# A change to a kernel

A Trainium2 kernel in raw Bass. Each change is traced through the code before it is run; then its result is given, and at the end why.

## The inputs

From the reference program:

~~~python
kernel_name = 'mk_gps_d2_gnn_r64_6ef481'
~~~

The reference program's inputs, by name, type and shape:

~~~text
x: float32 [128, 512]
src: int32 [2048]
dst: int32 [2048]
edge_weight: float32 [2048]
L0_gnn_W_gcn: float32 [2, 512, 512]
L0_gnn_b_gcn: float32 [2, 512]
L0_gnn_W_mlp: float32 [2, 512, 512]
L0_gnn_b_mlp: float32 [2, 512]
L0_mix_Wq: float32 [512, 512]
L0_mix_Wkv: float32 [1024, 512]
L0_ffn_Wg: float32 [512, 8]
L0_ffn_W1: float32 [8, 512, 1024]
L0_ffn_b1: float32 [8, 1024]
L0_ffn_W2: float32 [8, 1024, 512]
L0_ffn_b2: float32 [8, 512]
L1_gnn_W: float32 [512, 512]
L1_gnn_b: float32 [512]
L1_gnn_diffusion_weights: float32 [4]
L1_mix_W_qkv: float32 [512, 1536]
L1_mix_W_out: float32 [512, 512]
L1_mix_b_out: float32 [512]
L1_ffn_gate_w: float32 [512, 16]
L1_ffn_routing_bias: float32 [16]
L1_ffn_w1: float32 [16, 512, 1365]
L1_ffn_w2: float32 [16, 512, 1365]
L1_ffn_w3: float32 [16, 1365, 512]
L1_ffn_sw1: float32 [512, 1365]
L1_ffn_sw2: float32 [512, 1365]
L1_ffn_sw3: float32 [1365, 512]
~~~

## The kernel

This version passes the check below. Parts that the changes do not touch are left out, as marked.

~~~python
import numpy as np
import concourse.bass as bass
from concourse import mybir
ALU = mybir.AluOpType
ACT = mybir.ActivationFunctionType
AX_X = mybir.AxisListType.X
F32 = mybir.dt.float32
F32R = mybir.dt.float32r
I32 = mybir.dt.int32
P = 128
D = 512
KT = D // P
EDGES = 2048
ET = EDGES // P
EQ = 4
HEADS = 8
DH = D // HEADS
PAIRS = HEADS // 2
PW = 2 * (DH + 1)
E0 = 8
F0 = 1024
TOP0 = max(P * 2 // E0, 1)
EG = P // TOP0
GROUPS = E0 // EG
# ... lines 25 to 28 left out
NE = E1 + 1
CHUNK = [(0, 512), (512, 512), (1024, F1 - 1024)]
NC = len(CHUNK)
FT = -(-F1 // P)
JOIN = 3
JOINED = NE // JOIN * JOIN - (NE % JOIN == 0) * JOIN
assert NE - JOINED == 2
ALONE = JOIN
CARRY = [F1 * j // P * P for j in range(1, JOIN)]
CARRY = [0] + [F1 * j - c for j, c in zip(range(1, JOIN), CARRY)] + [0]
TILES = [(F1 + CARRY[j]) // P for j in range(JOIN - 1)] + [-(-(F1 + CARRY[JOIN - 1]) // P), FT]
LAST_ROWS = [P] * (JOIN - 1) + [F1 + CARRY[JOIN - 1] - (TILES[JOIN - 1] - 1) * P, F1 - (FT - 1) * P]
H_COLS = max(FT * P, F1 + max(CARRY))
DOWN = [[(0, 3), (3, 3), (6, 3), (9, n - 9)] for n in TILES]
HT_CHUNK = [[(0, 4), (4, 4), (8, n - 8)] for n in TILES]
W3_UNITS = len(DOWN[0])
UNITS = 2 * KT + W3_UNITS
SLOTS = 5
EARLY = 2
SMALL = (3 * ET, 2 * KT, 4, KT * E0, KT * E1, E1)
SETS = 2 * GROUPS * CHUNKS0
PAIRS_N = 6
SLOT = 3 * D
LN_EPS = 1e-5
ATT_EPS = 1e-6
LEAK = 0.01
TINY = 1e-37
LAST_EXPERTS = [slice(0, EG // 2), slice(EG // 2, EG)]
HALF = [slice(0, D // 2), slice(D // 2, D)]
HALF_T = [slice(0, KT // 2), slice(KT // 2, KT)]
def even(n):
    return n + n % 2
def up32(n):
    return -(-n // 32) * 32
def gps_kernel(nc, x, small_in, gcn_w, mlp_w, mlp_b, wq0, wk0, wv0, w1_0, b1_0, w2_0, b2_0,
               gnn_w, gnn_b, wq1, wk1, wv1, wout, bout, w1, w2, sw1, sw2, w3, out):
    base = up32(nc.sbuf_base)
    size_set = KT * EG * D * 4
    at_d = base + SLOTS * size_set + 32
    size_w = KT * D * 4
    size_pair = 2 * SLOT * 4
    def slot_at(i):
        return base + size_set * i
    def place(name, shape, dt, at):
        return nc.alloc_sbuf_tensor_at(name, shape, dt, offset=at)
    class Cursor:
        def __init__(self, at):
            self.at = at
        def __call__(self, name, shape, dt=F32):
            t = place(name, shape, dt, self.at)
            self.at += up32(int(np.prod(shape[1:])) * 4)
            return t
# ... lines 81 to 96 left out
    wk1_sb = c("wk1_sb", [P, KT, D])
# ... lines 98 to 117 left out
    x3 = x0
    xn = d("xn", [P, D])
    xnT = d("xnT", [P, KT, P])
    at_xT = d.at
    xT_hi = d("xT_hi", [P, KT, P], F32R)
    xT_lo = d("xT_lo", [P, KT, P], F32R)
# ... lines 124 to 127 left out
    ident = d("ident", [P, P])
# ... lines 129 to 138 left out
    def part(i):
        return small_sb[:, sum(SMALL[:i]):sum(SMALL[:i + 1])]
# ... lines 141 to 160 left out
    sums_first, x1_sum, unit_sum, mean2 = sums[:, 0:2], sums[:, 0:1], sums[:, 2:5], sums[:, 5:6]
    x1_total, minus_mean3, x3_squares = sums[:, 1:2], sums[:, 6:7], sums[:, 7:8]
# ... lines 163 to 204 left out
    ps = nc.alloc_psum_tensor("ps", [P, 8, 512], F32)
    def bank(i):
        return ps[:, i, :]
    def tiles(i):
        return ps[:, i, :].rearrange("p (t n) -> p t n", t=KT)
    def row_of(i):
        return ps[:, i:i + NC, :].rearrange("p b n -> p (b n)")[:, 0:F1]
    def half_tiles(i, b):
        return ps[:, i + b, HALF[0]].rearrange("p (t n) -> p t n", t=KT // 2)
    def half_bank(i):
        return ps[:, i, HALF[0]]
    x2_ps = [half_bank(4), half_bank(7)]
    unit_1_ps = [half_bank(2), half_bank(3)]
    wout_halves = [ps[:, 2, 0:1 + D // 2], half_bank(6)]
    x_halves = [ps[:, i, HALF[0]].rearrange("p (t n) -> p t n", t=KT // 2) for i in (0, 6)]
    mix_halves = [ps[:, i, HALF[0]].rearrange("p (t n) -> p t n", t=KT // 2) for i in (0, 7)]
    mean2_ps = ps[:, 5, 0:2]
    GATE = slice(even(F1), even(F1) + E1)
    gate1_out = ps[:, 2, even(F1) - 2 * D:even(F1) - 2 * D + E1]
    def both_halves(i):
        return ps[:, i:i + 2, HALF[0]].rearrange("p b (t n) -> p b t n", t=KT // 2)
    last_halves = [half_bank(7), half_bank(0)]
    def poly_bank(k):
        return bank(6 - k % 2)[:, 3 * P:4 * P]
    def sem(name):
        return nc.alloc_semaphore(name)
    ld_x, ld_small, ld_rows = sem("ld_x"), sem("ld_small"), sem("ld_rows")
# ... lines 232 to 244 left out
    xn_ready, xnT_ps, xnT_ready = sem("xn_ready"), sem("xnT_ps"), sem("xnT_ready")
# ... lines 246 to 248 left out
    q_ps, k_ps, v_ps = sem("q_ps"), sem("k_ps"), sem("v_ps")
# ... lines 250 to 267 left out
    x_hi_ready, x_lo_ready = sem("x_hi_ready"), sem("x_lo_ready")
# ... lines 269 to 273 left out
    N_CONSTS = 7
    RANK_STEPS = 4
    def row(v):
        return v.rearrange("(a n) -> a n", a=1)
    def set_no(g, r, w):
        return 2 * CHUNKS0 * g + CHUNKS0 * w + r
    def loads_of(n):
        return 16 * (n // SLOTS + 1)
    def used_of(n, t):
        return KT * n + t + 1
    def kind_of(e):
        return e % JOIN if e < JOINED else ALONE
    def unit_w1(e, k):
        return k if isinstance(e, int) and e == 0 else UNITS * e - KT + k
    def unit_w2(e, k):
        if isinstance(e, int) and e == 0:
            return unit_w1(0, KT + k)
        if isinstance(e, int) and e == NE - 1:
            return unit_w1(e, KT + 1 + k)
        return UNITS * e - KT + 2 * KT + k
    def unit_w3(e, u):
        if isinstance(e, int) and e == NE - 2:
            return unit_w1(NE - 1, KT if u == 0 else 2 * KT + u)
        if isinstance(e, int) and e == NE - 1:
            return unit_w1(e, 3 * KT + u)
        return UNITS * e + UNITS + u
    def pair_of_w1(e, k):
        return (k if isinstance(e, int) and e == 0 else k - KT) % PAIRS_N
    def pair_of_w2(e, k):
        if isinstance(e, int) and e in (0, NE - 1):
            return pair_of_w1(e, unit_w2(e, k) - unit_w1(e, 0))
        return (k + KT) % PAIRS_N
    def pair_of_w3(e, u):
        if isinstance(e, int) and e >= NE - 2:
            return pair_of_w1(NE - 1, unit_w3(e, u) - unit_w1(NE - 1, 0))
        return u % PAIRS_N
    block = nc.Block()
    with block as blk:
# ... lines 312 to 321 left out
            def load_set(g, r, w, t):
                slot = set_no(g, r, w) % SLOTS
                source = (w1_0, w2_0)[w]
                if set_no(g, r, w) == SETS - 1 and t == KT - 1:
                    for own, landed in zip(LAST_EXPERTS, (ld_set[slot][t], ld_last_experts)):
                        sp.dma_start(w_set[slot][:, t, own], source[g, r, :, t, own]).then_inc(landed, 16)
                    return
                sp.dma_start(w_set[slot][:, t], source[g, r, :, t]).then_inc(ld_set[slot][t], 16)
# ... lines 330 to 355 left out
            def load_up(raw, landed, w, k):
                sp.dma_start(raw[k][:], w[P * k:P * k + P, :]).then_inc(landed[k], 16)
# ... lines 358 to 365 left out
            def load_down(e, u, kind):
                t0, n = DOWN[kind][u]
                w = w3[bass.ds(e, 1)].rearrange("a p t n -> (a p) t n")
                sp.dma_start(w3_raw[u][:, 0:n], w[:, t0:t0 + n]).then_inc(ld_down[u], 16)
            def one(w, i):
                return w[bass.ds(i, 1)].rearrange("a r n -> (a r) n")
            def next_w1(e):
                for k in range(KT):
                    sp.wait_ge(lo_ready, unit_w1(e - 1, k) + 1)
                    load_up(w1_raw, ld_up[0], one(w1, e - 1), k)
            def next_w2(e):
                for k in range(KT):
                    sp.wait_ge(lo_ready, unit_w2(e - 1, k) + 1)
                    load_up(w2_raw, ld_up[1], one(w2, e - 1), k)
            def next_w3(e, kind):
                for u in range(W3_UNITS):
                    sp.wait_ge(lo_ready, unit_w3(e - 1, u) + 1)
                    load_down(e, u, kind)
# ... lines 384 to 415 left out
        def _(pool):
            pg = nc.gpsimd
            n = [0]
            def then(ins):
                n[0] += 1
                ins.then_inc(pool_seq, 1)
                pool.wait_ge(pool_seq, n[0])
# ... lines 423 to 438 left out
            def rsqrt_var(l):
                pool.wait_ge(var_ready, l + 1)
                pg.tensor_tensor(rstd[:], var_eps[:], neg_half[:], ALU.pow).then_inc(rstd_ready, 1)
# ... lines 442 to 447 left out
            def clear_pads(pairs):
                for i in pairs:
                    pg.memset(s_hi[i][:, F1:even(F1)].bitcast(F32), 0.0).then_inc(pads, 1)
                    pg.memset(s_lo[i][:, F1:even(F1)].bitcast(F32), 0.0).then_inc(pads, 1)
# ... lines 452 to 454 left out
            for k in range(KT):
                hi, lo = s_hi[pair_of_w1(0, k)][:, GATE], s_lo[pair_of_w1(0, k)][:, GATE]
                pg.tensor_copy(hi, gate1_w[:, k]).then_inc(gate_parts, 1)
                pool.wait_ge(gate_parts, 2 * k + 1)
                pg.tensor_tensor(lo, gate1_w[:, k], hi.bitcast(F32), ALU.subtract).then_inc(gate_parts, 1)
            pool.wait_ge(q_ps, 2)
            clear_pads(range(4, 5))
# ... lines 462 to 465 left out
        def _(act):
# ... lines 467 to 472 left out
            def copy_xnT(l, i):
                act.wait_ge(xnT_ps, l + 1)
                a.copy(xnT[:], tiles(i)).then_inc(xnT_ready, 1)
            def exp_q(l):
                act.wait_ge(negq_ready, l + 1)
                a.activation(neg_q[:], neg_q[:], ACT.Exp).then_inc(expq_ready, 1)
            def exp_k(l):
                act.wait_ge(negk_ready, l + 1)
                a.activation(neg_k[:], neg_k[:], ACT.Exp).then_inc(expk_ready, 1)
            def copy_v(l):
                act.wait_ge(v_ps, l + 1)
                v_in = bank(4).rearrange("p (h v) -> p h v", h=HEADS)
                if l == 0:
                    a.copy(v_aug[:, :, 0:DH], v_in).then_inc(v_ready, 1)
                else:
                    act.wait_ge(rstd_ready, 3)
                    a.activation(v_aug[:, :, 0:DH], v_in, ACT.Copy, scale=rstd[:]).then_inc(v_ready, 1)
            def copy_ah(i):
                act.wait_ge(ah_ps, i + 1)
                a.copy(ahT[:], tiles(1)).then_inc(ah_ready, 1)
            def leaked(layer):
                act.wait_ge(mlp_ps, layer + 1)
                a.mul(leak[:], bank(0), LEAK).then_inc(leak_ready, 1)
            copy_xnT(0, 0)
            act.wait_ge(y_ps, 1)
            a.copy(y[:], bank(1)).then_inc(y_ready, 1)
            exp_k(0)
            exp_q(0)
# ... lines 501 to 504 left out
            copy_xnT(1, 0)
            act.wait_ge(xn_ready, 2)
            act.dma_start(gnn_b_row[:], row(gnn_b)).then_inc(ld_gnn_b, 16)
            act.wait_ge(max0_ready, 1)
# ... lines 509 to 511 left out
                for r in range(CHUNKS0):
                    act.wait_ge(ffn_used, used_of(set_no(g, r, 0), KT - 1))
                    if CHUNKS0 * g + r > 0:
                        act.wait_ge(midT_ps, CHUNKS0 * g + r)
                    a.activation(mid[:], bank(3 + CHUNKS0 * g + r), ACT.Gelu).then_inc(mid_ready, 1)
                if g == 0:
                    act.wait_ge(ffn_used, used_of(set_no(g, 1, 1), KT - 1))
                    a.activation(unit_out[:], bank(2), ACT.Copy, accum_out=unit_sum[:, 0:1]).then_inc(unit_ready, 1)
            for b in range(2):
                act.wait_ge(unit_ps, b + 1)
                a.activation(unit_out[:, HALF[b]], unit_1_ps[b], ACT.Copy,
                             accum_out=unit_sum[:, 1 + b:2 + b]).then_inc(unit_ready, 1)
            for b in range(2):
                act.wait_ge(xnT_ps, 3 + b)
                a.copy(xnT[:, HALF_T[b]], x_halves[b]).then_inc(xnT_ready, 1)
            act.wait_ge(var_ready, 3)
            for b in range(2):
                a.copy(x2[:, HALF[b]], x2_ps[b]).then_inc(x2_ready, 1)
            def hi_up(g, pair, raw, landed, e):
                act.wait_ge(landed, 16 * (e + 1))
                if not (isinstance(g, int) and g < PAIRS_N):
                    act.wait_ge(used, g - PAIRS_N + 1)
                a.copy(s_hi[pair][:, 0:F1], raw[:]).then_inc(hi_ready, 1)
            def hi_w1(e, k):
                hi_up(unit_w1(e, k), pair_of_w1(e, k), w1_raw[k], ld_up[0][k], e)
            def hi_w2(e, k):
                hi_up(unit_w2(e, k), pair_of_w2(e, k), w2_raw[k], ld_up[1][k], e)
            def hi_w3(e, u, kind):
                n = DOWN[kind][u][1]
                act.wait_ge(ld_down[u], 16 * (e + 1))
                act.wait_ge(used, unit_w3(e, u) - PAIRS_N + 1)
                a.copy(s_hi[pair_of_w3(e, u)][:, 0:n * D], w3_raw[u][:, 0:n].rearrange("p t n -> p (t n)")).then_inc(hi_ready, 1)
            def silu(e):
                act.wait_ge(used, unit_w1(e, KT - 1) + 1)
                if not (isinstance(e, int) and e == 0):
                    act.wait_ge(h_ready, e)
                else:
                    act.wait_ge(rstd_ready, 4)
                a.activation(act_a[:], row_of(0), ACT.Silu, scale=rstd[:]).then_inc(act_ready, 1)
            def hT_to_hi(e, c, kind):
                act.wait_ge(hT_ps, NC * e + c + 1)
                t0, n = HT_CHUNK[kind][c]
                a.copy(hT_hi[:, t0:t0 + n], tiles(NC + c)[:, 0:n]).then_inc(hT_hi_ready, 1)
            exp_k(1)
            hi_w1(0, 0)
            copy_v(1)
            hi_w1(0, 1)
            act.wait_ge(zT_ps, 1)
            a.copy(zT[:], tiles(0)).then_inc(zT_ready, 1)
            exp_q(1)
            act.wait_ge(ld_wout, 16)
            for k in range(KT):
                if k > 1:
                    act.wait_ge(wout_sum_ready, k - 1)
                a.activation((xn, gnn)[k % 2][:], wout_sb[:, k, 2:2 + D], ACT.Copy, accum_out=wout_sum[:, k]).then_inc(wout_sum_ready, 1)
            for b in range(2):
                act.wait_ge(mixT_ps, 1 + b)
                a.copy(mixT[:, HALF_T[b]], mix_halves[b]).then_inc(mixT_ready, 1)
                if b == 0:
                    hi_w1(0, 2)
            act.wait_ge(x1_ready, 1)
            act.wait_ge(wout_sum_ready, KT)
            a.activation(xn[:], x1[:], ACT.Copy, accum_out=x1_total).then_inc(x1_total_ready, 1)
            hi_w1(0, 3)
            for b in range(2):
                act.wait_ge(xnT_ps, 5 + b)
                a.copy(xT_hi[:, HALF_T[b]], half_tiles(3, b)).then_inc(x_hi_ready, 1)
            act.wait_ge(xn_ready, 6)
            act.wait_ge(x1_total_ready, 1)
            a.activation(xn[:], x3[:], ACT.Square, scale=D ** -0.5, accum_out=x3_squares).then_inc(squares_ready, 1)
            act.wait_ge(q_ps, 2)
            act.wait_ge(k_ps, 2)
            hi_w2(0, 0)
            act.wait_ge(v_ps, 2)
            act.wait_ge(gnn1_ps, 1)
            hi_w2(0, 1)
            hi_w2(0, 2)
            hi_w2(0, 3)
            act.wait_ge(negmax1_ready, 1)
            a.activation(weights1[:, 1:1 + E1], logits1[:], ACT.Exp, bias=small[:, 0:1]).then_inc(exp1_ready, 1)
# ... lines 592 to 628 left out
            def last_hT_to_hi(c, u):
                act.wait_ge(used, unit_w3(last - 1, u) + 1)
                hT_to_hi(last, c, ALONE)
# ... lines 632 to 639 left out
        def _(dve):
            v = nc.vector
            n_seq = [0]
            def then(ins):
                n_seq[0] += 1
                ins.then_inc(seq, 1)
                dve.wait_ge(seq, n_seq[0])
            def variance(x_in):
                then(v.bn_stats(stats[:, 0:6], x_in))
                then(v.bn_aggr(mean_var[:], stats[:, 0:6]))
                v.tensor_scalar(var_eps[:], mean_var[:, 1:2], LN_EPS, None, ALU.add).then_inc(var_ready, 1)
            def normalise(l, x_in):
                dve.wait_ge(rstd_ready, l + 1)
                v.tensor_scalar(xn[:], x_in, mean_var[:, 0:1], rstd[:], ALU.subtract, ALU.mult).then_inc(xn_ready, 1)
            def layernorm(l, x_in):
                variance(x_in)
                normalise(l, x_in)
            def half_stats(x_in, b):
                then(v.bn_stats(stats[:, 6 * b:6 * b + 6], x_in))
            def halves_variance(x_in):
                for b in range(2):
                    half_stats(x_in[b], b)
                then(v.bn_aggr(mean_var[:], stats[:]))
                v.tensor_scalar(var_eps[:], mean_var[:, 1:2], LN_EPS, None, ALU.add).then_inc(var_ready, 1)
            def scale_xT():
                dve.wait_ge(scale_ps, 1)
                dve.wait_ge(xnT_ready, 4)
                v.tensor_tensor(xsT[:], xnT[:], bank(2)[:, 0:P].unsqueeze(1).to_broadcast([P, KT, P]),
                                ALU.mult).then_inc(xsT_ready, 1)
            def scaled_keys():
                dve.wait_ge(k_ps, 2)
                v.tensor_scalar(neg_k[:], bank(3), rstd[:], 0.0, ALU.mult, ALU.min).then_inc(negk_ready, 1)
                then(v.tensor_scalar(k_phi[:], bank(3), rstd[:], 0.0, ALU.mult, ALU.max))
                scale_xT()
                dve.wait_ge(expk_ready, 2)
                v.tensor_tensor(k_phi[:], k_phi[:], neg_k[:], ALU.add).then_inc(kphi_ready, 1)
            def negative(ready, i, neg, done):
                dve.wait_ge(*ready)
                v.tensor_scalar(neg[:], bank(i), 0.0, None, ALU.min).then_inc(done, 1)
            def phi(z, ready, i, neg, done):
                dve.wait_ge(*ready)
                v.scalar_tensor_tensor(z, bank(i), 0.0, neg[:], ALU.max, ALU.add).then_inc(done, 1)
            def negative_q(l):
                negative((q_ps, l + 1), 2, neg_q, negq_ready)
            def phi_q(l):
                phi(q_phi[:].rearrange("p a n -> p (a n)"), (expq_ready, l + 1), 2, neg_q, qphi_ready)
            def negative_k(l):
                negative((k_ps, l + 1), 3, neg_k, negk_ready)
            def phi_k(l):
                phi(k_phi[:], (expk_ready, l + 1), 3, neg_k, kphi_ready)
            def keep_diagonal(l):
                dve.wait_ge(kv_ps, l + 1)
                kv = ps[:, 5:7, 0:2 * PW].rearrange("p b (i c) -> p b i c", i=2)
                own = kv_diag[:].rearrange("p (b i) c -> p b i c", i=2)
                for half in range(2):
                    rows, cols = slice(DH * half, DH * half + DH), slice(PW // 2 * half, PW // 2 * half + PW // 2)
                    last = v.tensor_copy(own[rows, :, :, cols], kv[rows, :, :, cols])
                last.then_inc(kv_ready, 1)
            def attended(l):
                dve.wait_ge(att_ps, l + 1)
                o = ps[:, 3:5, 0:2 * PW].rearrange("p b (h c) -> p b h c", h=HEADS // 2)
                r = recip[:].rearrange("p (b h) -> p b h", b=2)
                then(v.tensor_scalar(r, o[:, :, :, DH], ATT_EPS, None, ALU.add))
                then(v.reciprocal(recip[:], recip[:]))
                v.tensor_tensor(mix[:].rearrange("p (b h c) -> p b h c", b=2, c=DH), o[:, :, :, 0:DH],
                                r.unsqueeze(3).to_broadcast([P, 2, HEADS // 2, DH]), ALU.mult).then_inc(mix_ready, 1)
            def attended_half(b):
                dve.wait_ge(att_ps, 2 + b)
                o = ps[:, 3 + b, 0:2 * PW].rearrange("p (h c) -> p h c", h=HEADS // 2)
                r = recip[:, HEADS // 2 * b:HEADS // 2 * b + HEADS // 2]
                then(v.tensor_scalar(r, o[:, :, DH], ATT_EPS, None, ALU.add))
                then(v.reciprocal(r, r))
                v.tensor_tensor(mix[:, HALF[b]].rearrange("p (h c) -> p h c", c=DH), o[:, :, 0:DH],
                                r.unsqueeze(2).to_broadcast([P, HEADS // 2, DH]), ALU.mult).then_inc(mix_ready, 1)
            def leaky(layer):
                dve.wait_ge(leak_ready, layer + 1)
                v.tensor_tensor(gnn[:], bank(0), leak[:], ALU.max).then_inc(gnn_ready, 1)
            def gcn_bias(layer):
                dve.wait_ge(gcn_ps, layer + 1)
                v.tensor_tensor(gcnT[:], tiles(7), gcn_bT_sb[:, layer].unsqueeze(2).to_broadcast([P, KT, P]),
                                ALU.add).then_inc(gcn_ready, 1)
            def lo_up(g, pair, raw):
                dve.wait_ge(hi_ready, g + 1)
                v.tensor_tensor(s_lo[pair][:, 0:F1], raw[:], s_hi[pair][:, 0:F1].bitcast(F32), ALU.subtract).then_inc(lo_ready, 1)
            def lo_w1(e, k):
                lo_up(unit_w1(e, k), pair_of_w1(e, k), w1_raw[k])
            def lo_w2(e, k):
                lo_up(unit_w2(e, k), pair_of_w2(e, k), w2_raw[k])
            def lo_w3(e, u, kind):
                n = DOWN[kind][u][1] * D
                dve.wait_ge(hi_ready, unit_w3(e, u) + 1)
                pair = pair_of_w3(e, u)
                v.tensor_tensor(s_lo[pair][:, 0:n], w3_raw[u][:, 0:n // D].rearrange("p t n -> p (t n)"),
                                s_hi[pair][:, 0:n].bitcast(F32), ALU.subtract).then_inc(lo_ready, 1)
            def fill_attention():
                v.memset(kv_diag[:], 0.0)
                v.memset(v_aug[:, :, DH:DH + 1], 1.0)
# ... lines 737 to 748 left out
                def of_edge(t):
                    return t[:, EQ * q:EQ * q + EQ].bitcast(F32).unsqueeze(2).to_broadcast([P, EQ, P])
# ... lines 751 to 765 left out
            then(v.tensor_tensor(deg[:, 2:3], deg[:, 1:2], deg[:, 3:4], ALU.mult))
            v.tensor_scalar(adj1[:], adj1[:], deg[:, 2:3], None, ALU.mult).then_inc(adj1_ready, 1)
            negative_k(0)
            dve.wait_ge(adjT_ps, 1)
            v.tensor_scalar(adjT[:], bank(5)[:, 0:P], deg[:, 2:3], None, ALU.mult)
            v.tensor_tensor(cnt[:, 1], bank(5)[:, P:2 * P], cnt[:, 0], ALU.add).then_inc(adjT_ready, 1)
            def power(k):
                dve.wait_ge(poly_ps, k)
                v.tensor_copy(poly_a[:, k], poly_bank(k)).then_inc(poly_ready, 1)
                dve.wait_ge(poly_ready, k + 1)
                then(v.scalar_tensor_tensor(polyT[:], poly_a[:, k], diff_w[:, k:k + 1], polyT[:], ALU.mult, ALU.add))
# ... lines 777 to 784 left out
            then(v.reciprocal(small[:, 5:6], small[:, 4:5]))
            v.tensor_scalar(poly_a[:, 0], cnt[:, 1], small[:, 5:6], None, ALU.mult).then_inc(poly_ready, 1)
            then(v.tensor_scalar(polyT[:], ident[:], diff_w[:, 0:1], None, ALU.mult))
            phi_q(0)
# ... lines 789 to 793 left out
            dve.wait_ge(poly_ps, 3)
            v.scalar_tensor_tensor(polyT[:], poly_bank(3), diff_w[:, 3:4], polyT[:], ALU.mult, ALU.add).then_inc(poly_ready, 1)
            attended(0)
            dve.wait_ge(mix_ready, 1)
# ... lines 798 to 803 left out
            then(v.reduce_max(small[:, 2:3], bank(1)[:, 0:E0], AX_X))
            v.tensor_scalar(small[:, 0:1], small[:, 2:3], -1.0, None, ALU.mult).then_inc(max0_ready, 1)
            dve.wait_ge(exp0_ready, 1)
            then(v.reciprocal(small[:, 3:4], small[:, 1:2]))
            v.tensor_scalar(probs0[:], probs0[:], small[:, 3:4], None, ALU.mult).then_inc(probs_ready, 1)
            dve.wait_ge(probs_bc, 1)
            def choose(g):
# ... lines 811 to 820 left out
                v.tensor_tensor(hot_gate[g][:], hot_tok[g][:], own.unsqueeze(2).to_broadcast([P, EG, TOP0]),
                                ALU.mult).then_inc(hot_gate_ready, 1)
            def copy_exT(g):
                dve.wait_ge(gather_ps, g + 1)
                v.tensor_copy(exT[g][:], tiles(1)).then_inc(exT_ready, 1)
            def copy_scatter(g):
                dve.wait_ge(gateT_ps, g + 1)
                v.tensor_copy(scatter[g][:], bank(1)[:, 0:P]).then_inc(scatter_ready, 1)
            def copy_midT(g, r):
                dve.wait_ge(midT_ps, CHUNKS0 * g + r + 1)
                v.tensor_copy(midT[r][:], tiles(0)).then_inc(midT_ready, 1)
            choose(0)
            v.memset(sums_first[:, 1:2], 0.0)
            v.tensor_scalar(x1_sum, mean_var[:, 0:1], float(D), None, ALU.mult)
            copy_exT(0)
            choose(1)
            copy_scatter(0)
            copy_midT(0, 0)
            copy_exT(1)
            copy_midT(0, 1)
            copy_scatter(1)
            dve.wait_ge(poly_sums_ps, 1)
            v.tensor_copy(poly_sums, bank(1)[0:1, 0:P]).then_inc(poly_sums_ready, 1)
            copy_midT(1, 0)
            copy_midT(1, 1)
            dve.wait_ge(mean2_ps_ready, 1)
            then(v.tensor_scalar(mean2, mean2_ps[:, 0:1], mean2_ps[:, 1:2], 1.0 / D, ALU.add, ALU.mult))
            for b in range(2):
                dve.wait_ge(ffn0_ps, b + 1)
                v.tensor_scalar(xn[:, HALF[b]], x2_ps[b], mean2, None, ALU.subtract).then_inc(xn_ready, 1)
            halves_variance(x2_ps)
            fill_attention()
            dve.wait_ge(rstd_ready, 3)
            v.tensor_scalar(scaled_polyT, polyT[:], rstd[:], None, ALU.mult).then_inc(scaled_poly_ready, 1)
            scaled_keys()
            lo_w1(0, 0)
            lo_w1(0, 1)
            keep_diagonal(1)
            negative_q(1)
            phi_q(1)
            dve.wait_ge(x2_ready, 2)
            dve.wait_ge(ld_l1_rows, 16)
            then(v.tensor_tensor(x1[:], x2[:], bout_all[:], ALU.add))
            attended_half(0)
            attended_half(1)
            dve.wait_ge(gnn1_ps, 1)
            v.scalar_tensor_tensor(x1[:], bank(1), 0.0, x1[:], ALU.max, ALU.add).then_inc(x1_ready, 1)
            dve.wait_ge(x1_ready, 1)
            lo_w1(0, 2)
            dve.wait_ge(x1_total_ready, 1)
            dve.wait_ge(wout_ps, 1)
            then(v.tensor_tensor(minus_mean3, wout_halves[0][:, 0:1], x1_total, ALU.add))
            then(v.tensor_scalar(minus_mean3, minus_mean3, -1.0 / D, None, ALU.mult))
            for b in range(2):
                dve.wait_ge(wout_ps, b + 1)
                v.scalar_tensor_tensor(x3[:, HALF[b]], wout_halves[b][:, 1 - b:1 - b + D // 2], minus_mean3, x1[:, HALF[b]],
                                       ALU.add, ALU.add).then_inc(xn_ready, 1)
            v.memset(h[:, F1:even(H_COLS)], 0.0)
            for b in range(2):
                dve.wait_ge(x_hi_ready, b + 1)
                v.tensor_tensor(xT_lo[:, HALF_T[b]], half_tiles(3, b), xT_hi[:, HALF_T[b]].bitcast(F32),
                                ALU.subtract).then_inc(x_lo_ready, 1)
            lo_w1(0, 3)
            dve.wait_ge(squares_ready, 1)
            v.tensor_scalar(var_eps[:], x3_squares, LN_EPS, None, ALU.add).then_inc(var_ready, 1)
            def gated(e, kind, carries):
                dve.wait_ge(act_ready, e + 1)
                dve.wait_ge(used, unit_w2(e, KT - 1) + 1)
                if not (isinstance(e, int) and e == 0):
                    dve.wait_ge(hT_ps, NC * e)
                at = CARRY[kind]
                if at:
                    left = TILES[kind - 1] * P
                    v.tensor_copy(h[:, 0:at], h[:, left:left + at]).then_inc(carry_ready, 1)
                    dve.wait_ge(carry_ready, carries)
                v.scalar_tensor_tensor(h[:, at:at + F1], act_a[:], weights1[:, bass.ds(e, 1)], row_of(NC),
                                       ALU.mult, ALU.mult).then_inc(h_ready, 1)
            def hT_to_lo(e, c, kind):
                dve.wait_ge(hT_hi_ready, NC * e + c + 1)
                t0, n = HT_CHUNK[kind][c]
                v.tensor_tensor(hT_lo[:, t0:t0 + n], tiles(NC + c)[:, 0:n], hT_hi[:, t0:t0 + n].bitcast(F32),
                                ALU.subtract).then_inc(hT_lo_ready, 1)
            def router_max():
                dve.wait_ge(used, unit_w1(0, KT - 1) + 1)
                dve.wait_ge(rstd_ready, 4)
                v.tensor_copy(weights1[:, 0:1], rstd[:])
                then(v.scalar_tensor_tensor(logits1[:], gate1_out, rstd[:], gate1_b, ALU.mult, ALU.add))
                then(v.reduce_max(small[:, 2:3], logits1[:], AX_X))
                v.tensor_scalar(small[:, 0:1], small[:, 2:3], -1.0, None, ALU.mult).then_inc(negmax1_ready, 1)
            def router():
                other = logits1[:].unsqueeze(1).to_broadcast([P, E1, E1])
# ... lines 912 to 948 left out
            def carries_by(e):
                return e // JOIN * (JOIN - 1) + e % JOIN
# ... lines 951 to 980 left out
            for b in range(2):
                dve.wait_ge(last_ps, b + 1)
                v.tensor_tensor(xn[:, HALF[b]], last_halves[b], x3[:, HALF[b]], ALU.add).then_inc(out_ready, 1)
        @blk.tensor
        def _(pe):
            t_ = nc.tensor
            mm = t_.matmul
            def transpose_x(l, i):
                pe.wait_ge(xn_ready, l + 1)
                for k in range(KT):
                    last = t_.transpose(tiles(i)[:, k], xn[:, P * k:P * k + P], ident[:])
                last.then_inc(xnT_ps, 1)
            def transpose_halves(l, rows, to):
                for b in range(2):
                    pe.wait_ge(xn_ready, 2 * l - 1 + b)
                    for k in range(KT // 2):
                        at = P * (KT // 2 * b + k)
                        last = t_.transpose(to[b][:, k], rows[:, at:at + P], ident[:])
                    last.then_inc(xnT_ps, 1)
            def project_q(w, rows, ms=range(KT)):
                for m in ms:
                    for k in range(KT):
                        last = mm(tiles(2)[:, m], w[:, k, P * m:P * m + P], rows[:, k], start=(k == 0), stop=(k == KT - 1))
                if KT - 1 in ms:
                    last.then_inc(q_ps, 1)
            def project_kv(i, done, w, ks=range(KT)):
                for k in ks:
                    last = mm(bank(i), xnT[:, k], w[:, k], start=(k == 0), stop=(k == KT - 1))
                if KT - 1 in ks:
                    last.then_inc(done, 1)
            def keys_values(l):
                pe.wait_ge(kphi_ready, l + 1)
                pe.wait_ge(v_ready, l + 1)
                for p in range(PAIRS):
                    last = mm(ps[:, 5 + p // 2, PW * (p % 2):PW * (p % 2) + PW], k_phi[:, P * p:P * p + P],
                              v_aug[:, 2 * p:2 * p + 2].rearrange("p h c -> p (h c)"), start=True, stop=True)
                last.then_inc(kv_ps, 1)
            def attend(l):
                pe.wait_ge(kv_ready, l + 1)
                pe.wait_ge(qphi_ready, l + 1)
                for p in range(PAIRS):
                    last = mm(ps[:, 3 + p // 2, PW * (p % 2):PW * (p % 2) + PW], q_phi[:, p], kv_diag[:, p], start=True, stop=True)
                    if l == 1 and p == PAIRS // 2 - 1:
                        last.then_inc(att_ps, 1)
                last.then_inc(att_ps, 1)
            def neighbours(rows, i, done, adj=adjT):
                for k in range(KT):
                    last = mm(tiles(i)[:, k], rows[:, P * k:P * k + P], adj[:], start=True, stop=True)
                last.then_inc(done, 1)
            def count_edges(q):
                pe.wait_ge(hot_ready, q + 1)
                for t in range(EQ):
                    last = mm(bank(7)[:, 0:3 * P], hot_src[q % 2][:, t], hot_dst[q % 2][:, t].rearrange("p a n -> p (a n)"),
                              start=(q == 0 and t == 0), stop=(q == ET // EQ - 1 and t == EQ - 1))
                last.then_inc(hot_used, 1)
            def power(k):
                pe.wait_ge(poly_ready, k)
                if k == 1:
                    last = t_.transpose(poly_bank(1), poly_a[:, 0], ident[:])
                else:
                    last = mm(poly_bank(k), poly_a[:, 0], poly_a[:, k - 1], start=True, stop=True)
                last.then_inc(poly_ps, 1)
            def gcn_product():
                pe.wait_ge(ld_gcn[1], 16)
                pe.wait_ge(ah_ready, 1)
                pe.wait_ge(gcn_ready, 1)
                for m in range(KT):
                    for k in range(KT):
                        last = mm(tiles(7)[:, m], gcn1_sb[:, k, P * m:P * m + P], ahT[:, k], start=(k == 0), stop=(k == KT - 1))
                last.then_inc(gcn_ps, 1)
            def mlp_bias(layer):
                mm(bank(0), ones[0:1, :], mlp_b_row[:, layer], start=True, stop=False)
            def mlp_product(layer):
                pe.wait_ge(ld_mlp[layer], 16)
                pe.wait_ge(gcn_ready, layer + 1)
                for k in range(KT):
                    last = mm(bank(0), gcnT[:, k], mlp_w_sb[layer][:, k], start=False, stop=(k == KT - 1))
                last.then_inc(mlp_ps, 1)
            def bias1(g, r):
                mm(bank(3 + CHUNKS0 * g + r), group_rows[:, g], b1_rows[r][:], start=True, stop=True)
            def bias2(g):
                if g == 0:
                    mm(bank(2), group_rows[:, g], b2_rows[:], start=True, stop=True)
                    return
                for b in range(2):
                    mm(unit_1_ps[b], group_rows[:, g], b2_rows[:, HALF[b]], start=True, stop=True)
            def keep_warm(steps, i):
                for _ in range(steps):
                    mm(tiles(i), ident[:], ones[:].unsqueeze(1).to_broadcast([P, KT, P]), start=True, stop=True)
            def keep_warm_briefly(steps, i):
                for _ in range(steps):
                    mm(tiles(i)[:, 0], ident[:], ones[:], start=True, stop=True)
# ... lines 1073 to 1076 left out
            keep_warm_briefly(2, 7)
            pe.wait_ge(xnT_ready, 1)
            pe.wait_ge(ld_k, 16)
            project_kv(3, k_ps, wk0_sb, range(2))
# ... lines 1081 to 1129 left out
            def gather(g):
                pe.wait_ge(tok_ready, g + 1)
                for k in range(KT):
                    last = mm(tiles(1)[:, k], xn[:, P * k:P * k + P], hot_tok[g][:].rearrange("p j t -> p (j t)"),
                              start=True, stop=True)
                last.then_inc(gather_ps, 1)
            def transpose_gate(g):
                pe.wait_ge(hot_gate_ready, g + 1)
                pe.wait_ge(exT_ready, g + 1)
                t_.transpose(bank(1)[:, 0:P], hot_gate[g][:].rearrange("p j t -> p (j t)"), ident[:]).then_inc(gateT_ps, 1)
            def ffn_up(g, r, t):
                n = set_no(g, r, 0)
                pe.wait_ge(ld_set[n % SLOTS][t], loads_of(n))
                for j in range(EG):
                    own = slice(TOP0 * j, TOP0 * j + TOP0)
                    last = mm(bank(3 + CHUNKS0 * g + r)[own], exT[g][:, t, own], w_set[n % SLOTS][:, t, j], start=False, stop=True,
                              skip_group_check=True)
                last.then_inc(ffn_used, 1)
            def transpose_mid(g, r):
                pe.wait_ge(mid_ready, CHUNKS0 * g + r + 1)
                if CHUNKS0 * g + r > 0:
                    pe.wait_ge(midT_ready, CHUNKS0 * g + r)
                for k in range(KT):
                    last = t_.transpose(tiles(0)[:, k], mid[:, P * k:P * k + P], ident[:])
                last.then_inc(midT_ps, 1)
            def ffn_down(g, r, t):
                n = set_no(g, r, 1)
                pe.wait_ge(ld_set[n % SLOTS][t], loads_of(n))
                for j in range(EG):
                    own = slice(TOP0 * j, TOP0 * j + TOP0)
                    last = mm(bank(2)[own], midT[r][:, t, own], w_set[n % SLOTS][:, t, j], start=False, stop=True,
                              skip_group_check=True)
                last.then_inc(ffn_used, 1)
# ... lines 1163 to 1166 left out
                def experts(b, js):
                    for j in js:
                        own = slice(TOP0 * j, TOP0 * j + TOP0)
                        last = mm(unit_1_ps[b][own], midT[r][:, t, own], w_set[n % SLOTS][:, t, j, HALF[b]], start=False, stop=True,
                                  skip_group_check=True)
                    return last
# ... lines 1173 to 1182 left out
            def scatter_first():
                pe.wait_ge(scatter_ready, 1)
                for b in range(2):
                    mm(x2_ps[b], ident[:], x1[:, HALF[b]], start=True, stop=True)
                    pe.wait_ge(unit_ready, 1)
                    mm(x2_ps[b], scatter[0][:], unit_out[:, HALF[b]], start=False, stop=True, skip_group_check=True)
            def mean_of_x1_and_first():
                mm(mean2_ps, ident[:], sums_first, start=True, stop=True)
                mm(mean2_ps[:, 0:1], scatter[0][:], unit_sum[:, 0:1], start=False, stop=True, skip_group_check=True)
            def scatter_last(b):
                mm(x2_ps[b], scatter[1][:], unit_out[:, HALF[b]], start=False, stop=True, skip_group_check=True).then_inc(ffn0_ps, 1)
            def mean_of_last():
                mm(mean2_ps, scatter[1][:], unit_sum[:, 1:3], start=False, stop=True, skip_group_check=True).then_inc(mean2_ps_ready, 1)
# ... lines 1196 to 1238 left out
            for t in range(KT - 1):
                ffn_down_halves(1, t)
                if t < KT - 2:
                    keep_warm(1, 1)
            pe.wait_ge(ld_gnn_b, 16)
            mm(bank(1), poly_sums, gnn_b_row[:], start=True, stop=False)
            ffn_down_halves(1, KT - 1)
            pe.wait_ge(unit_ready, 2)
            scatter_last(0)
            pe.wait_ge(unit_ready, 3)
            mean_of_last()
            scatter_last(1)
            transpose_halves(2, xn, x_halves)
            pe.wait_ge(ld_k, 32)
            for b in range(2):
                pe.wait_ge(xnT_ready, 3 + b)
                project_kv(3, k_ps, wk1_sb, range(2 * b, 2 * b + 2))
            pe.wait_ge(rstd_ready, 3)
            t_.transpose(bank(2)[:, 0:P], rstd[:].to_broadcast([P, P]), ident[:]).then_inc(scale_ps, 1)
            pe.wait_ge(ld_v, 32)
            pe.wait_ge(x2_ready, 2)
            project_kv(4, v_ps, wv1_sb)
            pe.wait_ge(scaled_poly_ready, 1)
            neighbours(xn, 0, zT_ps, scaled_polyT)
            pe.wait_ge(ld_q, 32)
            pe.wait_ge(xsT_ready, 1)
            project_q(wq1_sb, xsT, range(KT // 2))
            keys_values(1)
            project_q(wq1_sb, xsT, range(KT // 2, KT))
            def diffused(ks, cols=slice(0, D)):
                for k in ks:
                    last = mm(bank(1)[:, cols], zT[:, k], gnn_w_sb[:, k, cols], start=False, stop=(k == KT - 1 and cols == HALF[1]))
                return last
# ... lines 1272 to 1276 left out
            def transpose_mix(b):
                pe.wait_ge(mix_ready, 2 + b)
                for k in range(KT // 2):
                    at = P * (KT // 2 * b + k)
                    last = t_.transpose(mix_halves[b][:, k], mix[:, at:at + P], ident[:])
                last.then_inc(mixT_ps, 1)
            def project_out(b, ks):
                cols = (slice(1, 2 + D // 2), slice(2 + D // 2, 2 + D))[b]
                for k in ks:
                    last = mm(wout_halves[b], mixT[:, k], wout_sb[:, k, cols], start=(k == 0), stop=(k == KT - 1))
                if KT - 1 in ks:
                    last.then_inc(wout_ps, 1)
            transpose_mix(0)
            diffused(range(3, KT), HALF[1]).then_inc(gnn1_ps, 1)
            pe.wait_ge(ld_wout, 16)
            pe.wait_ge(wout_sum_ready, KT)
            pe.wait_ge(mixT_ready, 1)
            project_out(0, range(2))
            transpose_mix(1)
            project_out(1, range(2))
            pe.wait_ge(mixT_ready, 2)
            project_out(0, range(2, KT))
            project_out(1, range(2, KT))
            transpose_halves(3, x3, [half_tiles(3, b) for b in range(2)])
            def up(g, pair, i, k):
                pe.wait_ge(lo_ready, g + 1)
                if isinstance(g, int) and g == 2:
                    pe.wait_ge(x_hi_ready, 2)
                hi, lo = s_hi[pair], s_lo[pair]
                last_cols = E1 if isinstance(g, int) and g < KT else 0
                chunks = [(c0, even(n) + (last_cols if c0 + n == F1 else 0)) for c0, n in CHUNK]
                for c0, n in chunks:
                    for w in (hi, lo):
                        mm(bank(i + c0 // D)[:, 0:n], xT_hi[:, k], w[:, c0:c0 + n], start=(k == 0 and w is hi), stop=False)
                if isinstance(g, int) and g in (0, 2):
                    pe.wait_ge(x_lo_ready, g // 2 + 1)
                for c0, n in chunks:
                    last = mm(bank(i + c0 // D)[:, 0:n], xT_lo[:, k], hi[:, c0:c0 + n], start=False, stop=(k == KT - 1))
                last.then_inc(used, 1)
            def up_w1(e, k):
                if k == 0 and not (isinstance(e, int) and e == 0):
                    pe.wait_ge(act_ready, e)
                up(unit_w1(e, k), pair_of_w1(e, k), 0, k)
            def up_w2(e, k):
                if k == 0 and not (isinstance(e, int) and e == 0):
                    pe.wait_ge(hT_lo_ready, NC * e)
                up(unit_w2(e, k), pair_of_w2(e, k), NC, k)
            def transpose_h(e, c, kind):
                pe.wait_ge(h_ready, e + 1)
                t0, n = HT_CHUNK[kind][c]
                for t in range(n):
                    last = t_.transpose(tiles(NC + c)[:, t], h[:, P * (t0 + t):P * (t0 + t) + P], ident[:])
                last.then_inc(hT_ps, 1)
# ... lines 1330 to 1344 left out
            pe.wait_ge(gate_parts, 2 * KT)
            pe.wait_ge(x_hi_ready, 1)
            for k in range(KT):
                up_w1(0, k)
            for k in range(KT):
                up_w2(0, k)
            def body(e, kind):
                up_w1(e, 0)
                up_w1(e, 1)
                transpose_h(e - 1, 0, kind)
                up_w1(e, 2)
                transpose_h(e - 1, 1, kind)
                up_w1(e, 3)
                transpose_h(e - 1, 2, kind)
                for u in range(W3_UNITS):
                    down(e - 1, u, kind)
                for k in range(KT):
                    up_w2(e, k)
# ... lines 1363 to 1399 left out
def by_tile(w):
    return np.ascontiguousarray(w.reshape(-1, P, w.shape[-1]).transpose(1, 0, 2))
def down_rows(ws):
    full = np.zeros((NE, FT * P, D), ws[0].dtype)
    for e0 in range(0, JOINED, JOIN):
        rows = np.concatenate(ws[e0:e0 + JOIN])
        first = 0
        for j in range(JOIN):
            own = rows[first:first + TILES[j] * P]
            full[e0 + j, :len(own)] = own
            first += TILES[j] * P
    for e in range(JOINED, NE):
        full[e, :F1] = ws[e]
    return full.reshape(NE, FT, P, D).swapaxes(1, 2)
def laid_out(i):
# ... lines 1415 to 1419 left out
    small += [i["L0_gnn_b_gcn"].reshape(2 * KT, P).T, np.tile(i["L1_gnn_diffusion_weights"], (P, 1))]
    small += [by_tile(i[k]).reshape(P, -1) for k in ("L0_ffn_Wg", "L1_ffn_gate_w")]
    small += [np.tile(i["L1_ffn_routing_bias"], (P, 1))]
# ... lines 1423 to 1435 left out
def kernel(**inputs):
# ... lines 1437 to 1440 left out
    for name, laid in laid_out({k: np.asarray(v) for k, v in inputs.items()}).items():
        a = np.ascontiguousarray(laid)
        arrays[f"in_{name}"] = a
        args.append(nc.dram_tensor(f"in_{name}", a.shape, mybir.dt.from_np(a.dtype), kind="ExternalInput").ap())
    args.append(nc.dram_tensor("out_x", (P, D), F32, kind="ExternalOutput").ap())
# ... lines 1446 to 1449 left out
~~~

## The check

Each version is built for the chip and then run in the instruction-level simulator with its race detector on. The run must end, and the outputs must be finite and agree with the reference within bounds. A version can fail by a data race, a semaphore race, a deadlock, NaN or inf, wrong values, a read of memory that it has not written, or a refusal by the build. The simulator fills memory that was never written with NaN and refuses most reads of bytes that still belong to an earlier tile. The race detector takes semaphore waits and drains, with what follows from them, as order. Queue order serves between TensorE's matmuls and transposes, except in the row-tile case below; on another engine it does not order a compute instruction's write after an earlier compute instruction's read, whatever the distance. It also counts as data races, when nothing orders them, two engines on one PSUM bank and 32-partition quadrant, reads included; two matmuls from different row tiles of one tiling mode into one bank and quadrant; and two Pool instructions in which different Q7 cores both read or both write the same 16 partitions, the cores being counted from each operand's start partition. A wait on an engine's compute instruction covers its earlier compute instructions. Most reads of SBUF or PSUM bytes last written under another tensor's name are refused, padding included.

## Change 1, to the kernel above

~~~diff
--- before.py
+++ after.py
@@ -56,6 +56,7 @@
 LAST_EXPERTS = [slice(0, EG // 2), slice(EG // 2, EG)]
 HALF = [slice(0, D // 2), slice(D // 2, D)]
 HALF_T = [slice(0, KT // 2), slice(KT // 2, KT)]
+FIRST = [(0, slice(0, 1)), (0, slice(1, 2)), (1, slice(2, 4))]
 def even(n):
     return n + n % 2
 def up32(n):
@@ -216,7 +217,7 @@
     x2_ps = [half_bank(4), half_bank(7)]
     unit_1_ps = [half_bank(2), half_bank(3)]
     wout_halves = [ps[:, 2, 0:1 + D // 2], half_bank(6)]
-    x_halves = [ps[:, i, HALF[0]].rearrange("p (t n) -> p t n", t=KT // 2) for i in (0, 6)]
+    x_parts, x3_parts = ([tiles(i)[:, 0:n] for i, n in zip(banks, (1, 1, 2))] for banks in ((0, 2, 6), (3, 5, 4)))
     mix_halves = [ps[:, i, HALF[0]].rearrange("p (t n) -> p t n", t=KT // 2) for i in (0, 7)]
     mean2_ps = ps[:, 5, 0:2]
     GATE = slice(even(F1), even(F1) + E1)
@@ -521,9 +522,9 @@
                 act.wait_ge(unit_ps, b + 1)
                 a.activation(unit_out[:, HALF[b]], unit_1_ps[b], ACT.Copy,
                              accum_out=unit_sum[:, 1 + b:2 + b]).then_inc(unit_ready, 1)
-            for b in range(2):
-                act.wait_ge(xnT_ps, 3 + b)
-                a.copy(xnT[:, HALF_T[b]], x_halves[b]).then_inc(xnT_ready, 1)
+            for i, (_, ts) in enumerate(FIRST):
+                act.wait_ge(xnT_ps, 3 + i)
+                a.copy(xnT[:, ts], x_parts[i]).then_inc(xnT_ready, 1)
             act.wait_ge(var_ready, 3)
             for b in range(2):
                 a.copy(x2[:, HALF[b]], x2_ps[b]).then_inc(x2_ready, 1)
@@ -573,10 +574,10 @@
             act.wait_ge(wout_sum_ready, KT)
             a.activation(xn[:], x1[:], ACT.Copy, accum_out=x1_total).then_inc(x1_total_ready, 1)
             hi_w1(0, 3)
-            for b in range(2):
-                act.wait_ge(xnT_ps, 5 + b)
-                a.copy(xT_hi[:, HALF_T[b]], half_tiles(3, b)).then_inc(x_hi_ready, 1)
-            act.wait_ge(xn_ready, 6)
+            for i, (_, ts) in enumerate(FIRST):
+                act.wait_ge(xnT_ps, 6 + i)
+                a.copy(xT_hi[:, ts], x3_parts[i]).then_inc(x_hi_ready, 1)
+            act.wait_ge(xn_ready, 7)
             act.wait_ge(x1_total_ready, 1)
             a.activation(xn[:], x3[:], ACT.Square, scale=D ** -0.5, accum_out=x3_squares).then_inc(squares_ready, 1)
             act.wait_ge(q_ps, 2)
@@ -663,7 +664,7 @@
                 v.tensor_scalar(var_eps[:], mean_var[:, 1:2], LN_EPS, None, ALU.add).then_inc(var_ready, 1)
             def scale_xT():
                 dve.wait_ge(scale_ps, 1)
-                dve.wait_ge(xnT_ready, 4)
+                dve.wait_ge(xnT_ready, 5)
                 v.tensor_tensor(xsT[:], xnT[:], bank(2)[:, 0:P].unsqueeze(1).to_broadcast([P, KT, P]),
                                 ALU.mult).then_inc(xsT_ready, 1)
             def scaled_keys():
@@ -845,9 +846,11 @@
             copy_midT(1, 1)
             dve.wait_ge(mean2_ps_ready, 1)
             then(v.tensor_scalar(mean2, mean2_ps[:, 0:1], mean2_ps[:, 1:2], 1.0 / D, ALU.add, ALU.mult))
-            for b in range(2):
+            for b, ts in FIRST:
                 dve.wait_ge(ffn0_ps, b + 1)
-                v.tensor_scalar(xn[:, HALF[b]], x2_ps[b], mean2, None, ALU.subtract).then_inc(xn_ready, 1)
+                cols = slice(P * ts.start, P * ts.stop)
+                own = slice(P * (ts.start - KT // 2 * b), P * (ts.stop - KT // 2 * b))
+                v.tensor_scalar(xn[:, cols], x2_ps[b][:, own], mean2, None, ALU.subtract).then_inc(xn_ready, 1)
             halves_variance(x2_ps)
             fill_attention()
             dve.wait_ge(rstd_ready, 3)
@@ -869,17 +872,15 @@
             lo_w1(0, 2)
             dve.wait_ge(x1_total_ready, 1)
             dve.wait_ge(wout_ps, 1)
-            then(v.tensor_tensor(minus_mean3, wout_halves[0][:, 0:1], x1_total, ALU.add))
-            then(v.tensor_scalar(minus_mean3, minus_mean3, -1.0 / D, None, ALU.mult))
+            then(v.tensor_scalar(minus_mean3, wout_halves[0][:, 0:1], x1_total, -1.0 / D, ALU.add, ALU.mult))
             for b in range(2):
                 dve.wait_ge(wout_ps, b + 1)
                 v.scalar_tensor_tensor(x3[:, HALF[b]], wout_halves[b][:, 1 - b:1 - b + D // 2], minus_mean3, x1[:, HALF[b]],
                                        ALU.add, ALU.add).then_inc(xn_ready, 1)
             v.memset(h[:, F1:even(H_COLS)], 0.0)
-            for b in range(2):
-                dve.wait_ge(x_hi_ready, b + 1)
-                v.tensor_tensor(xT_lo[:, HALF_T[b]], half_tiles(3, b), xT_hi[:, HALF_T[b]].bitcast(F32),
-                                ALU.subtract).then_inc(x_lo_ready, 1)
+            for i, (_, ts) in enumerate(FIRST):
+                dve.wait_ge(x_hi_ready, i + 1)
+                v.tensor_tensor(xT_lo[:, ts], x3_parts[i], xT_hi[:, ts].bitcast(F32), ALU.subtract).then_inc(x_lo_ready, 1)
             lo_w1(0, 3)
             dve.wait_ge(squares_ready, 1)
             v.tensor_scalar(var_eps[:], x3_squares, LN_EPS, None, ALU.add).then_inc(var_ready, 1)
@@ -990,12 +991,11 @@
                 for k in range(KT):
                     last = t_.transpose(tiles(i)[:, k], xn[:, P * k:P * k + P], ident[:])
                 last.then_inc(xnT_ps, 1)
-            def transpose_halves(l, rows, to):
-                for b in range(2):
-                    pe.wait_ge(xn_ready, 2 * l - 1 + b)
-                    for k in range(KT // 2):
-                        at = P * (KT // 2 * b + k)
-                        last = t_.transpose(to[b][:, k], rows[:, at:at + P], ident[:])
+            def transpose_parts(rows_ready, rows, to):
+                for i, (_, ts) in enumerate(FIRST):
+                    pe.wait_ge(xn_ready, rows_ready[i])
+                    for t in range(ts.start, ts.stop):
+                        last = t_.transpose(to[i][:, t - ts.start], rows[:, P * t:P * t + P], ident[:])
                     last.then_inc(xnT_ps, 1)
             def project_q(w, rows, ms=range(KT)):
                 for m in ms:
@@ -1248,11 +1248,11 @@
             pe.wait_ge(unit_ready, 3)
             mean_of_last()
             scatter_last(1)
-            transpose_halves(2, xn, x_halves)
+            transpose_parts((3, 4, 5), xn, x_parts)
             pe.wait_ge(ld_k, 32)
-            for b in range(2):
-                pe.wait_ge(xnT_ready, 3 + b)
-                project_kv(3, k_ps, wk1_sb, range(2 * b, 2 * b + 2))
+            for i, (_, ts) in enumerate(FIRST):
+                pe.wait_ge(xnT_ready, 3 + i)
+                project_kv(3, k_ps, wk1_sb, range(ts.start, ts.stop))
             pe.wait_ge(rstd_ready, 3)
             t_.transpose(bank(2)[:, 0:P], rstd[:].to_broadcast([P, P]), ident[:]).then_inc(scale_ps, 1)
             pe.wait_ge(ld_v, 32)
@@ -1297,19 +1297,19 @@
             pe.wait_ge(mixT_ready, 2)
             project_out(0, range(2, KT))
             project_out(1, range(2, KT))
-            transpose_halves(3, x3, [half_tiles(3, b) for b in range(2)])
+            transpose_parts((6, 6, 7), x3, x3_parts)
             def up(g, pair, i, k):
                 pe.wait_ge(lo_ready, g + 1)
-                if isinstance(g, int) and g == 2:
-                    pe.wait_ge(x_hi_ready, 2)
+                if isinstance(g, int) and g in (1, 2):
+                    pe.wait_ge(x_hi_ready, g + 1)
                 hi, lo = s_hi[pair], s_lo[pair]
                 last_cols = E1 if isinstance(g, int) and g < KT else 0
                 chunks = [(c0, even(n) + (last_cols if c0 + n == F1 else 0)) for c0, n in CHUNK]
                 for c0, n in chunks:
                     for w in (hi, lo):
                         mm(bank(i + c0 // D)[:, 0:n], xT_hi[:, k], w[:, c0:c0 + n], start=(k == 0 and w is hi), stop=False)
-                if isinstance(g, int) and g in (0, 2):
-                    pe.wait_ge(x_lo_ready, g // 2 + 1)
+                if isinstance(g, int) and g < len(FIRST):
+                    pe.wait_ge(x_lo_ready, g + 1)
                 for c0, n in chunks:
                     last = mm(bank(i + c0 // D)[:, 0:n], xT_lo[:, k], hi[:, c0:c0 + n], start=False, stop=(k == KT - 1))
                 last.then_inc(used, 1)
~~~

### Trace

1. The hunks, in order.
 - Constants: `FIRST` maps part to (half, tile range): (0, tile 0), (0, tile 1), (1, tiles 2 and 3).
 - PSUM names: `x_halves` (banks 0, 6) becomes `x_parts` (banks 0, 2, 6). `x3_parts` uses banks 3, 5, 4 where banks 3 and 4 served.
 - ScalarE, xnT copies: three, waiting on `xnT_ps` 3 to 5.
 - ScalarE, xT_hi copies: three, waiting on `xnT_ps` 6 to 8; the wait before Square becomes `xn_ready` 7.
 - VectorE, `scale_xT`: waits for `xnT_ready` 5.
 - VectorE, centred xn: three writes.
 - VectorE, `minus_mean3`: two instructions become one; xT_lo is written in three parts.
 - TensorE: `transpose_parts` replaces `transpose_halves`.
 - TensorE, keys projection: over three parts.
 - TensorE, x3 transposes and `up`: waits on `x_hi_ready` and `x_lo_ready` for units 0, 1, 2.

2. Names and shapes. The generator for `x_parts, x3_parts` yields exactly two lists. `tiles(i)[:, 0:n]` is [128, n, 128] with n = 1, 1, 2, matching `xnT[:, ts]` and `xT_hi[:, ts]`, whose `ts` widths are 1, 1, 2. In `transpose_parts`, `t - ts.start` runs 0; 0; 0 and 1, inside each part. For the centred write, part 0 gives cols 0:128 and own 0:128; part 1 gives 128:256 and 128:256; part 2 gives 256:512 and own 0:256 of bank 7. All 512 columns are written once.

3. `xn_ready` counts. Two layernorms leave 2 (`act.wait_ge(xn_ready, 2)` is kept). The centred parts make 3, 4, 5 and the x3 halves 6, 7. `transpose_parts((3, 4, 5), xn, x_parts)` matches. For x3, `(6, 6, 7)`: tiles 0 and 1 both lie in half 0, which is complete at 6, and tiles 2 and 3 at 7. ScalarE waits for 7 before Square reads all of x3. Every printed increment comes from VectorE.

4. `xnT_ps` and `xnT_ready`. `copy_xnT(0, 0)` and `copy_xnT(1, 0)` use 1 and 2. The three x2 parts make `xnT_ps` 3, 4, 5 and the x3 parts 6, 7, 8; the ScalarE waits `3 + i` and `6 + i` give exactly these. `xnT_ready` becomes 3, 4, 5. The keys loop takes `range(0, 1)`, `range(1, 2)`, `range(2, 4)` under waits 3, 4, 5. `start` is true only at k = 0, and `k_ps` rises only in the third call, where `KT - 1 in ks`. `scale_xT` reads all four tiles after 5. The counts agree.

5. Bank 2 is a new destination for x2 tile 1. Could an earlier reader still be in it? It held `unit_1_ps[0]`, read by the ScalarE copy that raises `unit_ready` to 2; the bank 3 copy raises it to 3. TensorE runs `pe.wait_ge(unit_ready, 2)` and `pe.wait_ge(unit_ready, 3)` before these transposes, so both reads are over. Afterwards `t_.transpose(bank(2)[:, 0:P], rstd...)` overwrites the same columns. The ScalarE read of `x_parts[1]` raises `xnT_ready` to 4, and TensorE has waited for 5 in the keys loop before that transpose. Both sides are ordered.

6. Do two engines meet in one bank while the x2 parts stream? ScalarE reads banks 0, 2, 6 one after another; TensorE writes 0, 2, 6 and then 3. Each part has its own bank, and a ScalarE read begins only after that part's increment. VectorE reads only banks 4 and 7 at this time, and TensorE does not write 4 again until `pe.wait_ge(x2_ready, 2)`. While VectorE reads bank 4 after `ffn0_ps` 1, TensorE writes bank 5 (`mean_of_last`) and bank 7; `mean2_ps_ready` has gated VectorE past bank 5's writes. The Trainium skill's PSUM page counts conflicts by bank and 32-partition quadrant; separate banks satisfy it. Later, `neighbours(xn, 0, ...)` into bank 0 and `keys_values(1)` into bank 6 follow the wait for 5.

7. Bank 5 is new for x3 tile 1. Its last printed contents are the key-value products of `keys_values(1)`, in banks 5 and 6, read by `keep_diagonal(1)`, which raises `kv_ready` to 2 on its last copy. `attend(1)` waits `kv_ready` 2 on TensorE, well before the x3 transposes. The earlier `mean2_ps` read precedes that on VectorE, whose later increment covers it. Banks 3 and 4 were read by `attended_half`, whose increments 2 and 3 of `mix_ready` TensorE awaits in `transpose_mix`. No reader remains.

8. The x3 readers against each other. For part 0, ScalarE reads bank 3 and increments `x_hi_ready` to 1; only then does VectorE read bank 3, while ScalarE may be in bank 5 and TensorE in bank 4. Part 1: bank 5 by VectorE after 2. Part 2: bank 4 after 3. Had tiles 0 and 1 shared a bank, the VectorE read of one would have met the ScalarE read of the other; the three banks keep them apart. VectorE's second x3 half reads bank 6 while TensorE writes 3 and 5, also apart.

9. `up` for the first expert. Unit 0: `x_hi_ready` 1 is awaited before the loop, and `x_lo_ready` 1 inside. Unit 1: now 2 and 2, for tile 1. Unit 2: 3 and 3, which cover tiles 2 and 3, so unit 3 needs none. Banks written by w1 are 0 to 2: `wout_halves[0]` in bank 2 has been read once `xn_ready` is 6. Unit 4, the first of w2, writes banks 3 to 5 after `x_lo_ready` 3, hence after all x3 reads. A dynamic unit number fails `isinstance` and skips the comparison.

10. A cycle? ScalarE issues `hi_w1(0, 3)` before the x_hi copies without a `used` wait, since 3 < `PAIRS_N`. VectorE issues the x_lo parts before `lo_w1(0, 3)`; they need only ScalarE and the transposes. TensorE in unit 0 needs `lo_ready` 1, already issued. The chain has no back edge.

11. Fused `minus_mean3`: `tensor_scalar` with input in PSUM, a [P, 1] SBUF pointer scalar and an immediate computes (wout + total) * (-1/D), the same value as before. Only one tensor input is in PSUM. `x1_total_ready` and `wout_ps` are both awaited above it. The removed `then` separated the two steps of the old pair; the remaining one still orders the write before the x3 reads, and `n_seq` counts itself.

12. xn reuse. The new xn writes follow `ffn0_ps`, issued after the gathers. ScalarE's overwrite of xn follows `zT_ps`, which comes after the transposes and `neighbours`. Waits in the left-out lines, such as 592 to 628 and 1196 to 1238, cannot be checked.

13. Forecast: no fault was found. The riskiest new access is the x2 tile 1 transpose into bank 2, closed by `pe.wait_ge(unit_ready, 3)` before it and the `xnT_ready` 5 wait after it; bank 5 is closed by `attend(1)` waiting on `kv_ready`. The change should pass.

Verdict before the run: it passes the check (chance of passing: 90 in 100).

### Result

The version passed the check. It also gave the right result on a Trainium2 chip.

## Why change 1 passed

A near version failed with a data race:

~~~text
PsumBankConflict: PSUM bank conflict (core 0): Activation READ(ps) and the earlier PE WRITE(ps) both use PSUM bank 0, partitions 0-31, and nothing orders them: the earlier instruction is PE instruction #330 and engine Activation is only synchronized with PE instructions through #329.
Prior Instruction I-2365 :  PE Matmult wait:S[xn_ready]>=4 out=[dt.float32@ps_set+128:[[4096, 128], [1, 128]]] in=[dt.float32@ident_106_set:[[128, 128], [1, 128]], dt.float32@xn_99_set+128:[[512, 128], [1, 128]]] start_tensor_calc=True stop_tensor_calc=True is_transpose=True tile_size=(128, 128) tile_position=(0, 0)  update:S[xnT_ps]++1
[cut]
~~~

From that version to this one (the hunks that bear on the fault; 2 others are left out):

~~~diff
--- before.py
+++ after.py
@@ -218,5 +218,5 @@
     unit_1_ps = [half_bank(2), half_bank(3)]
     wout_halves = [ps[:, 2, 0:1 + D // 2], half_bank(6)]
-    x_halves = [ps[:, i, HALF[0]].rearrange("p (t n) -> p t n", t=KT // 2) for i in (0, 6)]
+    x_parts, x3_parts = ([tiles(i)[:, 0:n] for i, n in zip(banks, (1, 1, 2))] for banks in ((0, 2, 6), (3, 5, 4)))
     mix_halves = [ps[:, i, HALF[0]].rearrange("p (t n) -> p t n", t=KT // 2) for i in (0, 7)]
     mean2_ps = ps[:, 5, 0:2]
@@ -523,8 +523,7 @@
                 a.activation(unit_out[:, HALF[b]], unit_1_ps[b], ACT.Copy,
                              accum_out=unit_sum[:, 1 + b:2 + b]).then_inc(unit_ready, 1)
-            for i, (b, ts) in enumerate(FIRST):
+            for i, (_, ts) in enumerate(FIRST):
                 act.wait_ge(xnT_ps, 3 + i)
-                own = slice(ts.start - KT // 2 * b, ts.stop - KT // 2 * b)
-                a.copy(xnT[:, ts], x_halves[b][:, own]).then_inc(xnT_ready, 1)
+                a.copy(xnT[:, ts], x_parts[i]).then_inc(xnT_ready, 1)
             act.wait_ge(var_ready, 3)
             for b in range(2):
@@ -576,8 +575,7 @@
             a.activation(xn[:], x1[:], ACT.Copy, accum_out=x1_total).then_inc(x1_total_ready, 1)
             hi_w1(0, 3)
-            for i, (b, ts) in enumerate(FIRST):
+            for i, (_, ts) in enumerate(FIRST):
                 act.wait_ge(xnT_ps, 6 + i)
-                own = slice(ts.start - KT // 2 * b, ts.stop - KT // 2 * b)
-                a.copy(xT_hi[:, ts], half_tiles(3, b)[:, own]).then_inc(x_hi_ready, 1)
+                a.copy(xT_hi[:, ts], x3_parts[i]).then_inc(x_hi_ready, 1)
             act.wait_ge(xn_ready, 7)
             act.wait_ge(x1_total_ready, 1)
@@ -996,8 +993,8 @@
                 last.then_inc(xnT_ps, 1)
             def transpose_parts(rows_ready, rows, to):
-                for i, (b, ts) in enumerate(FIRST):
+                for i, (_, ts) in enumerate(FIRST):
                     pe.wait_ge(xn_ready, rows_ready[i])
                     for t in range(ts.start, ts.stop):
-                        last = t_.transpose(to[b][:, t - KT // 2 * b], rows[:, P * t:P * t + P], ident[:])
+                        last = t_.transpose(to[i][:, t - ts.start], rows[:, P * t:P * t + P], ident[:])
                     last.then_inc(xnT_ps, 1)
             def project_q(w, rows, ms=range(KT)):
@@ -1252,7 +1249,7 @@
             mean_of_last()
             scatter_last(1)
-            transpose_parts((3, 4, 5), xn, x_halves)
+            transpose_parts((3, 4, 5), xn, x_parts)
             pe.wait_ge(ld_k, 32)
-            for i, (b, ts) in enumerate(FIRST):
+            for i, (_, ts) in enumerate(FIRST):
                 pe.wait_ge(xnT_ready, 3 + i)
                 project_kv(3, k_ps, wk1_sb, range(ts.start, ts.stop))
@@ -1301,5 +1298,5 @@
             project_out(0, range(2, KT))
             project_out(1, range(2, KT))
-            transpose_parts((6, 6, 7), x3, [half_tiles(3, b) for b in range(2)])
+            transpose_parts((6, 6, 7), x3, x3_parts)
             def up(g, pair, i, k):
                 pe.wait_ge(lo_ready, g + 1)
~~~

The deciding rule is the check's: two engines may not use one PSUM bank and 32-partition quadrant unordered, even in different columns. The Trainium skill's PSUM page reports this as a real hardware error.

Splitting the first half lets ScalarE copy tile 0 after `xnT_ps` 3 while TensorE still transposes tile 1 under `xn_ready` 4. What keeps this safe is `x_parts`, which puts the parts in banks 0, 2 and 6, with `to[i][:, t - ts.start]` as the destination.

The near version wrote `to[b][:, t - KT // 2 * b]` into `x_halves`, so tiles 0 and 1 shared bank 0. Its message names the TensorE write to `ps_set+128` with `wait:S[xn_ready]>=4`, which is tile 1. ScalarE was synchronized only through PE #329, although #330 was still unordered. The part of the message shown stops before the ScalarE instruction; the copy of tile 0, which waits only for `xnT_ps` 3, fits it.

Before this change, one increment followed both transposes of a half, so a copy never began between them. The x3 path had the same sharing, in bank 3; `x3_parts` uses banks 3, 5 and 4. That x3 conflict was not run.

The trace in hindsight. The forecast was right. Step 6 decided it: "Each part has its own bank". Step 8 applied this to x3.

One false step: step 6 says that while VectorE reads bank 4, "TensorE writes bank 5 (`mean_of_last`) and bank 7". VectorE first waits for `mean2_ps_ready`, which `mean_of_last` raises, so the bank 5 write is complete, as the step's own next clause grants; of these two, only bank 7 can still be written.

Step 7 rested on the call of `attend(1)`, which is not printed. Printed lines close it too: `keep_diagonal(1)` precedes `attended_half` on VectorE, and `transpose_mix` awaits `mix_ready`. Step 12's gather calls are also left out. The pass settles both doubts for the simulator; the separate chip run gave the right result.

To carry over. When a transpose or copy stage is split into smaller signalled parts, check that each part has its own PSUM bank, since a reader released by one part can meet TensorE writing the next part in other columns of the same bank.
